# A change to a kernel

A Trainium2 kernel in raw Bass. Each change is traced through the code before it is run; then its result is given, and at the end why.

## The inputs

From the reference program:

~~~python
kernel_name = 'mk_decoder_preln_d1_seqx_r8_6ad89b'
~~~

The reference program's inputs, by name, type and shape:

~~~text
x: float32 [16, 128, 256]
ctx_2048: float32 [16, 128, 256]
L0_attn_q_a_w: float32 [256, 192]
L0_attn_q_a_ln_w: float32 [192]
L0_attn_q_b_w: float32 [192, 6144]
L0_attn_kv_a_w: float32 [256, 128]
L0_attn_kv_a_ln_w: float32 [64]
L0_attn_kv_b_w: float32 [64, 8192]
L0_attn_o_w: float32 [4096, 256]
L0_xattn_time_decay: float32 [256]
L0_xattn_time_first: float32 [256]
L0_ffn_Wr: float32 [256, 8]
L0_ffn_Wg: float32 [8, 256, 176]
L0_ffn_Wu: float32 [8, 256, 176]
L0_ffn_Wd: float32 [8, 176, 256]
L0_ffn_Sg: float32 [256, 704]
L0_ffn_Su: float32 [256, 704]
L0_ffn_Sd: float32 [704, 256]
L0_ffn_Wsg: float32 [256, 1]
~~~

## The kernel

This version passes the check below. Parts that the changes do not touch are left out, as marked.

~~~python
# ... lines 1 to 6 stand in the diff
BF16 = mybir.dt.bfloat16
ALU = mybir.AluOpType
ACT = mybir.ActivationFunctionType
AX = mybir.AxisListType
B, S, D = 16, 128, 256
TOK = B * S
KT = D // 128
CH = 512
NCH = TOK // CH
BC = CH // S
NH, QLR, KVLR, DR, DN, DV = 32, 192, 64, 64, 128, 128
QR2 = QLR - 128
HG = 4
NG = NH // HG
# ... lines 21 to 24 left out
FF = E * FE + FS
FT = -(-FF // 128)
NR = E + 1
NEG = -1e38
SEG = S + 1
# ... lines 30 to 42 stand in the diff
MW_SLOTS = (6, 7, 8, 10)
WO_SLOTS = (2, 3)
PIECE = 2 * FF // 4
PIECES = ([("d", 0, a, 4, 128) for a in range(0, FT - 1, 4)] + [("d", 0, FT - 1, 1, FF - 128 * (FT - 1))]
          + [("gu", k, a, PIECE, 128) for k in range(KT) for a in range(0, 2 * FF, PIECE)])
EARLY = len([q for q in PIECES if q[0] == "d"])
STAGES = 3
def fw(f):
    return min(128, FF - 128 * f)
class Linked:
    def __init__(self, eng, sem):
        self.eng, self.sem, self.base, self.made = eng, sem, 0, 0
    def start(self, base):
        self.base, self.made = base, 0
    def link(self, result):
        result.then_inc(self.sem, 1)
        self.made += 1
        self.eng.wait_ge(self.sem, self.base + self.made)
def decoder_program(nc, xT_d, ctx_d, td_d, tf_d, qaw_d, qaln_d, kvw_d, kvln_d, head_d, wr_d,
                    wgu_d, wd_d, rope_d, mask_d, ident_d, low_d, sel_d, out_d):
    stack = ExitStack()
    with stack:
        def sem(name):
            return stack.enter_context(nc.semaphore(name))
        def sb(ctx, name, shape, dt=F32):
            return ctx.enter_context(nc.sbuf_tensor(name, shape, dt))
        x = sb(stack, "x", [128, KT, TOK])
# ... lines 70 to 77 left out
        xw = sb(stack, "xw", [128, KT, WT])
        sqw = sb(stack, "sqw", [128, KT, WT])
# ... lines 80 to 85 left out
        qq, e1, e2 = (sb(stack, n, [128, SEGS, S]) for n in ("qq", "e1", "e2"))
# ... lines 87 to 93 left out
        att = ExitStack()
# ... lines 95 to 100 left out
        qn1h = sb(att, "qn1h", [128, TOK], F32R)
        qn1l = sb(att, "qn1l", [128, TOK], F32R)
        qn2 = sb(att, "qn2", [128, TOK], F32R)
        ka = sb(att, "ka", [128, TOK])
        ckv = sb(att, "ckv", [128, B, KVLR + 1])
        raw_m = sb(att, "raw_m", [128, HG, MCOL])
        raw_v = sb(att, "raw_v", [128, HG, VCOL])
        mwh = sb(att, "mwh", [128, HG, 2, 128], F32R)
        mwl = sb(att, "mwl", [128, HG, 2, 128], F32R)
# ... lines 110 to 121 left out
        qaw = sb(att, "qaw", [128, KT, 128 + 2 * QR2])
# ... lines 123 to 133 left out
        ffn = ExitStack()
        wguh = sb(ffn, "wguh", [128, KT, 2 * FF], F32R)
        wgul = sb(ffn, "wgul", [128, KT, 2 * FF], F32R)
        sel = sb(ffn, "sel", [2 * NR, FT * 128], F32R)
# ... lines 138 to 140 left out
        staging = ExitStack()
        selraw = sb(staging, "selraw", [2 * NR, FT * 128])
# ... lines 143 to 147 left out
        wdh = sb(ffn, "wdh", [128, FT, D], F32R)
        wdl = sb(ffn, "wdl", [128, FT, D], F32R)
        stage = sb(ffn, "stage", [128, STAGES, PIECE])
        ffn.close()
        x_in = [sem(f"x_in{t}") for t in range(NCH)]
        ident_in, w_in, const_in, raw_m_in, raw_v_in, v_in, sel_in, out_done = (sem(n) for n in (
            "ident_in", "w_in", "const_in", "raw_m_in", "raw_v_in", "v_in", "sel_in", "out_done"))
        stage_in = [sem(f"stage_in{i}") for i in range(STAGES)]
        const_set = sem("const_set")
        cast_set = sem("cast_set")
        (pmean_done, pxc_done, psq_done, pvar_done, pstat_set, prinv_set, lvar_done, lstat_set, lrinv_set, pr_done, pxn_done, qproj_done, kproj_done,
         qsquares_set, ksquares_set, raw_set, qr_done, qn_set, kr_done, ckn_set, keys_set, ckvT_done, ckv_set) = (
            sem(n) for n in ("pmean_done", "pxc_done", "psq_done", "pvar_done", "pstat_set", "prinv_set",
                             "lvar_done", "lstat_set", "lrinv_set", "pr_done",
                             "pxn_done", "qproj_done", "kproj_done", "qsquares_set", "ksquares_set", "raw_set",
                             "qr_done", "qn_set", "kr_done", "ckn_set", "keys_set", "ckvT_done", "ckv_set"))
        prep_chain = sem("prep_chain")
        mw_done, mwh_set, mwl_set, rot_set, wo_done, woh_set, wol_set = (sem(n) for n in (
            "mw_done", "mwh_set", "mwl_set", "rot_set", "wo_done", "woh_set", "wol_set"))
        qp_done, qs_set, qu_set, qcos_set, q_set = (sem(n) for n in (
            "qp_done", "qs_set", "qu_set", "qcos_set", "q_set"))
        s_done, max_done, p_done, pT_done, pT_set, pv_done, o_done, oT_done, oTh_set, oTl_set = (
            sem(n) for n in ("s_done", "max_done", "p_done", "pT_done", "pT_set", "pv_done",
                             "o_done", "oT_done", "oTh_set", "oTl_set"))
        rsum_set, y_done, y_added = sem("rsum_set"), sem("y_done"), sem("y_added")
        piece_h, sel_set = sem("piece_h"), sem("sel_set")
        piece_l = [sem("piece_l0"), sem("piece_l1")]
        decay_exp, wkv_ready = sem("decay_exp"), sem("wkv_ready")
        mean_done, xc_done, sq_done, var_done, stat_set, rinv_set, r_done, xn_done = (sem(n) for n in (
            "mean_done", "xc_done", "sq_done", "var_done", "stat_set", "rinv_set", "r_done", "xn_done"))
        (kp_set, ww_set, pp_set, qmax_set, d1_set, d2_set, d3_set, d4_set, e1b_set, e2b_set, e1_set, e2_set, g_set, states_set, e2v_set,
         e1a_set, n_set, wkv_done) = (
            sem(n) for n in ("kp_set", "ww_set", "pp_set", "qmax_set", "d1_set", "d2_set", "d3_set", "d4_set", "e1b_set", "e2b_set", "e1_set",
                             "e2_set", "g_set", "states_set", "e2v_set", "e1a_set", "n_set", "wkv_done"))
        hh_set, hl_set, logit_done, lmax_set, lexp_set, cw_set, cT_done, cT_set = (sem(n) for n in (
            "hh_set", "hl_set", "logit_done", "lmax_set", "lexp_set", "cw_set", "cT_done", "cT_set"))
        primed = (gate_done, up_done, share_done, silu_done, mix_done, prod_done, acth_set, actl_set,
# ... lines 185 to 191 stand in the diff
        WO_BANK, MW_BANK = Y_BANK, Y_BANK + 1
        G_BANK, U_BANK, C_BANK, Z_BANK, W_BANK = 0, 2, 4, 5, 7
        def bank(i):
            return ps[:, i, :]
        def toks(t):
            return bass.ds(t * CH, CH)
        def f32(ap):
            return ap.bitcast(F32)
# ... lines 200 to 203 left out
        def wtoks(w):
            return bass.ds(w * WT, WT)
        def held(w):
            return bass.ds((w % (2 * WAVES)) * WT, WT)
        def over_k(ap):
            return ap.unsqueeze(1).to_broadcast([ap.shape[0], KT, ap.shape[-1]])
        def now(eng, s, value):
            if not (isinstance(value, int) and value <= 0):
                eng.wait_ge(s, value)
        def over_groups(eng, body):
            body(0, True, False)
            with eng.Fori(1, NG - 1) as gi:
                body(gi, False, False)
            body(NG - 1, False, True)
        NORM_COLS, LATENT_COLS = slice(0, BC), slice(BC, 3 * BC)
        def wave_part(c, step):
            return WAVES * (c + 1) + step // PARTS, step % PARTS
# ... lines 221 to 224 left out
        def rotated(j):
            return raw_m[:, j, MCOL - 2 * DR:].rearrange("p (a c) -> p a c", a=2)
# ... lines 227 to 238 left out
        def _(sp):
            sp.dma_start(x[:, :, toks(0)], xT_d[:, :, toks(0)]).then_inc(x_in[0], 16)
            sp.dma_start(ident[:, :], ident_d).then_inc(ident_in, 16)
            for dst, src in ((qaw[:, :, :], qaw_d), (kvw[:, :, :], kvw_d), (lnw[:, 0:2], qaln_d),
                             (lnw[0:KVLR, 2:3], kvln_d), (rope[:, :, :], rope_d)):
                sp.dma_start(dst, src).then_inc(w_in, 16)
            for t in range(1, NCH):
                sp.dma_start(x[:, :, toks(t)], xT_d[:, :, toks(t)]).then_inc(x_in[t], 16)
            for dst, src in ((maskf[:, :], mask_d), (td[:, :], td_d),
                             (tf[:, :], tf_d), (wr[:, :, :], wr_d),
                             (low[:, :, :], low_d)):
                sp.dma_start(dst, src).then_inc(const_in, 16)
            def load_m(gi):
                sp.dma_start(raw_m[:, :, :].rearrange("p a b -> p (a b)"),
                             head_d[bass.ds(gi, 1), :, 0:HG * MCOL].rearrange("a p n -> (a p) n")
                             ).then_inc(raw_m_in, 16)
# ... lines 255 to 260 left out
            with sp.Fori(1, NG) as gi:
                sp.wait_ge(mw_done, gi * HG)
# ... lines 263 to 270 left out
            def load_piece(n):
# ... lines 272 to 275 left out
                if kind == "gu":
                    src, dst = wgu_d[128 * k:128 * k + 128, a:a + w], stage[:, n % STAGES, 0:w]
                else:
                    src = wd_d[128 * a:128 * a + rows * w, :].rearrange("(f p) n -> p f n", p=rows)
                    dst = stage[0:rows, n % STAGES, 0:w * D].rearrange("p (f n) -> p f n", n=D)
                sp.dma_start(dst, src).then_inc(stage_in[n % STAGES], 16)
            for n in range(EARLY + STAGES):
                load_piece(n)
            for w in range(1, WAVES):
                sp.wait_ge(wkv_done, w)
                load_v_wave(w)
            sp.wait_ge(y_added, KT * NG * NCH)
# ... lines 288 to 290 left out
            with sp.Fori(0, NCH - 1) as c:
                for i in range(WAVES):
                    w = WAVES * (c + 1) + i
# ... lines 294 to 301 left out
        def _(pool):
# ... lines 303 to 321 left out
            def rot_parts(head, j):
                pool.wait_ge(mwh_set, head + 1)
                pool.tensor_tensor(mwl[:, j, :, KVLR:], rotated(j), f32(mwh[:, j, :, KVLR:]), ALU.subtract
                                   ).then_inc(rot_set, 1)
            def times_sine(job):
                pool.wait_ge(qs_set, job + 1)
                now(pool, q_set, job)
# ... lines 329 to 334 left out
            def inverse_deviation(w, i):
                pool.wait_ge(stat_set, 2 * w + i + 1)
                pool.tensor_tensor(rinv[:, :], stat[:, :], power[:, 0:WB], ALU.pow).then_inc(rinv_set, 1)
            def pool_part(w, part):
                if part in (1, 12):
                    inverse_deviation(w, part // 12)
                elif part == 3:
                    before, after = pp[:, :, 0:S], pp[:, :, 1:]
                    pool.wait_ge(pp_set, w + 1)
                    pool.tensor_tensor(e1b[:, :, 1:], before, after, ALU.subtract).then_inc(d1_set, 1)
                    pool.tensor_tensor(e2b[:, :, 1:], kp[:, :, 1:], after, ALU.subtract).then_inc(d2_set, 1)
                elif part == 6:
# ... lines 347 to 353 stand in the diff
                elif part == 8:
                    pool.wait_ge(e1_set, w + 1)
                    pool.wait_ge(states_set, w + 1)
                    pool.tensor_tensor(g[:, :, 1:], e1[:, :, :], aa[:, :, 0:S], ALU.mult).then_inc(e1a_set, 1)
                elif part == 9:
                    pool.wait_ge(e1a_set, w + 1)
                    pool.tensor_tensor(g[:, :, 1:], g[:, :, 1:], v[:, :, :], ALU.add).then_inc(n_set, 1)
                elif part == 14:
                    pool.wait_ge(hh_set, w + 1)
                    pool.tensor_tensor(hl[:, :, held(w)], xw[:, :, :], f32(hh[:, :, held(w)]), ALU.subtract
                                       ).then_inc(hl_set, 1)
            def low_piece(n):
                raw, hi, lo = piece(n)
                pool.wait_ge(piece_h, n + 1)
                pool.tensor_tensor(lo, raw, f32(hi), ALU.subtract).then_inc(piece_l[0], 1)
            def pool_group(gi, first, last):
                for k in range(QUADS):
# ... lines 371 to 375 left out
                    if last:
                        if k < EARLY:
                            low_piece(k)
                        for part in QUAD_PARTS.get(k, ()):
                            pool_part(0, part)
            over_groups(pool, pool_group)
            for n, (w, part) in enumerate(BETWEEN):
                pool_part(w, part)
                if EARLY + n < len(PIECES) and not by_dve(EARLY + n):
                    low_piece(EARLY + n)
            def pool_chunk(c, waves):
                for f in range(FT):
                    w, n = fw(f), FT * c + f + 1
                    if waves:
                        pool_part(*wave_part(c, 2 * f))
                    pool.wait_ge(acth_set, n + 1)
                    pool.tensor_tensor(actl[0:w, f % 3, :], act_t[0:w, f % 2, :], f32(acth[0:w, f % 3, :]),
                                       ALU.subtract).then_inc(actl_set, 1)
                    if waves:
                        pool_part(*wave_part(c, 2 * f + 1))
            over_chunks(pool, pool_chunk)
        @block.vector
# ... lines 398 to 403 stand in the diff
                dve.tensor_tensor(xc[:, t % 2, :, :], x[:, :, toks(t)], over_k(bank(NORM_BANK)), ALU.subtract
                                  ).then_inc(pxc_done, 1)
            def query_latent(t):
                dve.wait_ge(raw_set, t + 1)
# ... lines 408 to 413 left out
                dve.tensor_tensor(qn1l[:, toks(t)], pt1[:, :], f32(qn1h[:, toks(t)]), ALU.subtract)
                low_rows = qn2[QR2:, toks(t)]
                link(dve.tensor_tensor(low_rows, pt2[QR2:, :], f32(low_rows), ALU.subtract))
                dve.sem_inc(qn_set, 1)
            def key_latent(t):
                dve.wait_ge(kr_done, t + 1)
                now(dve, ckvT_done, t)
# ... lines 421 to 429 left out
            def statistic(src, cols, ready, done, t):
                dve.wait_ge(ready, t + 1)
                dve.tensor_tensor(pstat[:, cols], src[:, cols], epsr[:, cols], ALU.add).then_inc(done, 1)
# ... lines 433 to 436 left out
                                  ).then_inc(pxn_done, 1)
            center_chunk(0)
            norm_chunk(0)
# ... lines 440 to 445 stand in the diff
                    norm_chunk(u + 1)
                if u:
                    query_latent(u - 1)
# ... lines 449 to 455 left out
            dve.memset(wdec[:, :, 0:1], NEG)
            dve.memset(kp[:, :, 0:1], NEG)
            dve.memset(e1b[:, :, 0:1], 0.0)
# ... lines 459 to 469 stand in the diff
                                  ).then_inc(wol_set, 1)
            def take_query(job, m):
                par = m // HG % 2
                dve.wait_ge(qs_set, job + 1)
                now(dve, s_done, HG * (m // HG) - HG + job - m)
# ... lines 475 to 481 left out
            def negative_max(n, m):
                dve.wait_ge(s_done, n + 1)
                now(dve, p_done, n - 1)
# ... lines 485 to 487 left out
            def normalise(n):
# ... lines 489 to 492 left out
                now(dve, oT_done, n)
# ... lines 494 to 496 left out
            def outputs_low(n, m):
                par, b = m // BC % 2, m % BC
                dve.wait_ge(oTh_set, n + 1)
                dve.tensor_tensor(oTl[:, par, :, b * S:b * S + S],
                                  bank(OT_BANK)[:, 0:NP * S].rearrange("p (a s) -> p a s", a=NP),
                                  f32(oTh[:, par, :, b * S:b * S + S]), ALU.subtract).then_inc(oTl_set, 1)
            def add_outputs(it, c):
                for m in range(KT):
# ... lines 505 to 512 stand in the diff
            negative_max(0, 0)
            wave = Linked(dve, wave_chain)
            def flat(a):
                return a[:, :, :].rearrange("p a b -> p (a b)")
            def ktile(a, k):
                return a[:, WB * k:WB * (k + 1), :]
            def over_e(ap):
                return ap.unsqueeze(2).to_broadcast([128, WB, E])
            def center(w, i):
                now(dve, hl_set, w)
                dve.wait_ge(mean_done, 2 * w + i + 1)
                dve.tensor_tensor(xw[:, :, :], x[:, :, wtoks(w)], over_k(bank(W_BANK)[:, 0:WT]), ALU.subtract
                                  ).then_inc(xc_done, 1)
            def variance(w, i):
                dve.wait_ge(var_done, 2 * w + i + 1)
                dve.tensor_scalar(stat[:, :], bank(W_BANK)[:, 0:WB], LN_EPS, None, ALU.add).then_inc(stat_set, 1)
            def running_maximum(w):
                dve.wait_ge(r_done, 2 * w + 1)
                for k in range(KT):
                    last = dve.tensor_tensor(ktile(kp, k)[:, :, 1:], by_b(xw[:, k, :]), by_b(bank(W_BANK)[:, 0:WT]),
# ... lines 533 to 536 left out
            def output_maximum(w):
                dve.wait_ge(ww_set, w + 1)
                dve.wait_ge(pp_set, w + 1)
                dve.tensor_tensor(qq[:, :, :], e2[:, :, :], pp[:, :, 0:S], ALU.max).then_inc(qmax_set, 1)
                dve.wait_ge(qmax_set, w + 1)
                dve.tensor_tensor(e1[:, :, :], pp[:, :, 0:S], qq[:, :, :], ALU.subtract).then_inc(d3_set, 1)
# ... lines 543 to 549 left out
            def denominator(w):
                dve.wait_ge(e1_set, w + 1)
                dve.wait_ge(e2_set, w + 1)
                wave.link(dve.tensor_tensor(qq[:, :, :], e1[:, :, :], bb[:, :, 0:S], ALU.mult))
                wave.link(dve.tensor_tensor(qq[:, :, :], qq[:, :, :], e2[:, :, :], ALU.add))
            def add_wkv(w):
                dve.wait_ge(n_set, w + 1)
                wave.link(dve.tensor_tensor(e1[:, :, :], g[:, :, 1:], qq[:, :, :], ALU.mult))
                for k in range(KT):
                    xs = by_b(x[:, k, wtoks(w)])
                    last = dve.tensor_tensor(xs, xs, ktile(e1, k), ALU.add)
                last.then_inc(wkv_done, 1)
            def logits(w):
# ... lines 563 to 566 left out
                dve.tensor_tensor(pr[:, :, :], lg[:, :, 0:E], over_e(rt[:, 0, :]), ALU.subtract).then_inc(lmax_set, 1)
            def choose(w):
# ... lines 569 to 584 left out
                dve.tensor_tensor(cwp[:, :, NR:], cw[:, :, :], f32(cwp[:, :, 0:NR]), ALU.subtract).then_inc(cw_set, 1)
            def dve_part(w, part):
                if part == 0:
                    wave.start(LINKS * w)
                if part in (0, 11):
                    center(w, part // 11)
                elif part in (1, 12):
                    variance(w, part // 12)
                elif part == 2:
                    running_maximum(w)
                elif part == 3:
                    output_maximum(w)
                elif part == 4:
                    dve.tensor_tensor(e2[:, :, :], e2[:, :, :], qq[:, :, :], ALU.subtract).then_inc(d4_set, 1)
# ... lines 599 to 608 stand in the diff
                elif part == 13:
                    dve.wait_ge(r_done, 2 * w + 2)
                    dve.tensor_tensor(xw[:, :, :], xw[:, :, :], over_k(bank(W_BANK)[:, 0:WT]), ALU.mult
                                      ).then_inc(xn_done, 1)
                elif part == 14:
                    logits(w)
                elif part == 15:
                    choose(w)
                    assert wave.made == LINKS, wave.made
            def dve_group(gi, first, last):
                for k in range(QUADS):
# ... lines 620 to 636 left out
                    if k in MW_SLOTS and not last:
                        j = MW_SLOTS.index(k)
                        mw_low(HG * gi + HG + j, j)
                    if last:
                        for part in QUAD_PARTS.get(k, ()):
                            dve_part(0, part)
            over_groups(dve, dve_group)
            normalise(NG * QUADS - 1)
            outputs_low(NG * QUADS - 1, QUADS - 1)
            add_outputs(NG * NCH - 1, NCH - 1)
            def low_piece(n):
                raw, hi, lo = piece(n)
                dve.wait_ge(piece_h, n + 1)
                dve.tensor_tensor(lo, raw, f32(hi), ALU.subtract).then_inc(piece_l[1], 1)
            for n, (w, part) in enumerate(BETWEEN):
                dve_part(w, part)
# ... lines 653 to 656 left out
            def dve_chunk(c, waves):
                for f in range(FT):
                    w, n, free = fw(f), FT * c + f + 1, FT * c + max(f - 1, 0) + 1
                    part = act_t[0:w, f % 2, :]
                    if waves:
                        dve_part(*wave_part(c, 2 * f))
                    dve.wait_ge(up_done, n + 1)
                    dve.wait_ge(silu_done, n + 1)
# ... lines 665 to 675 stand in the diff
                                      ).then_inc(z_added, 1)
# ... lines 677 to 682 stand in the diff
                act.activation(sq[:, :, :], xc[:, t % 2, :, :], ACT.Square).then_inc(psq_done, 1)
            square_chunk(0)
# ... lines 685 to 690 stand in the diff
                    now(act, lvar_done, u)
                    act.wait_ge(qproj_done, u + 1)
                    act.activation(sqp[:, 0:2, :], ps[:, P_BANK:P_BANK + 2, :], ACT.Square).then_inc(qsquares_set, 1)
                    act.activation(raw[:, u % 2, 0:2, :], ps[:, P_BANK:P_BANK + 2, :], ACT.Copy)
                if u >= 2:
                    t = u - 2
                    act.wait_ge(ckvT_done, t + 1)
                    act.activation(ckv[:, BC * t:BC * (t + 1), 0:KVLR],
                                   bank(RQ_BANK)[:, 0:BC * KVLR].rearrange("p (b c) -> p b c", c=KVLR), ACT.Copy
                                   ).then_inc(ckv_set, 1)
                if u < NCH:
                    act.wait_ge(kproj_done, u + 1)
                    act.activation(sqp[:, 2, :], bank(P_BANK + 2), ACT.Square).then_inc(ksquares_set, 1)
                    act.activation(raw[:, u % 2, 2:4, :], ps[:, P_BANK + 2:P_BANK + 4, :], ACT.Copy
                                   ).then_inc(raw_set, 1)
            act.wait_ge(ident_in, 16)
            act.wait_ge(const_in, 16 * 5)
# ... lines 708 to 719 stand in the diff
                act.activation(woh[:, j, :], bank(WO_BANK)[:, 0:D], ACT.Copy).then_inc(woh_set, 1)
            def exponentials(n, m):
                act.wait_ge(max_done, n + 1)
                now(act, pT_done, n - 1)
# ... lines 724 to 727 left out
            def probs_out(n):
                act.wait_ge(pT_done, n + 1)
                now(act, pv_done, n)
                act.activation(pT[:, :, :].rearrange("p h q -> p (h q)"), bank(PT_BANK), ACT.Copy
                               ).then_inc(pT_set, 1)
            def outputs_high(n, m, it):
                par, b = m // BC % 2, m % BC
                act.wait_ge(oT_done, n + 1)
                now(act, y_done, KT * (it - 1))
                act.activation(oTh[:, par, :, b * S:b * S + S],
                               bank(OT_BANK)[:, 0:NP * S].rearrange("p (a s) -> p a s", a=NP), ACT.Copy
                               ).then_inc(oTh_set, 1)
            def swap_halves(job):
                half = DR // 2
                act.wait_ge(qp_done, job + 1)
# ... lines 743 to 750 stand in the diff
            def square(w, i):
                act.wait_ge(xc_done, 2 * w + i + 1)
                act.activation(sqw[:, :, :], xw[:, :, :], ACT.Square).then_inc(sq_done, 1)
            def exp_of(a, ready, done, w):
                act.wait_ge(ready, w + 1)
                act.activation(a, a, ACT.Exp).then_inc(done, 1)
            def act_part(w, part):
                if part in (0, 11):
                    square(w, part // 11)
                elif part == 3:
                    act.wait_ge(kp_set, w + 1)
                    for k in range(KT):
                        rows = slice(WB * k, WB * (k + 1))
                        last = act.activation(e2[:, rows, :], kp[:, rows, 1:], ACT.Identity, bias=tf[:, k:k + 1])
                    last.then_inc(ww_set, 1)
                elif part == 5:
                    act.wait_ge(d1_set, w + 1)
                    for k in range(KT):
                        a = e1b[:, WB * k:WB * (k + 1), 1:]
                        last = act.activation(a, a, ACT.Exp, bias=td[:, k:k + 1])
                    last.then_inc(e1b_set, 1)
                    exp_of(e2b[:, :, 1:], d2_set, e2b_set, w)
                    exp_of(e1[:, :, :], d3_set, e1_set, w)
                    exp_of(e2[:, :, :], d4_set, e2_set, w)
                elif part == 13:
                    act.wait_ge(xn_done, w + 1)
                    act.activation(hh[:, :, held(w)], xw[:, :, :], ACT.Copy).then_inc(hh_set, 1)
                elif part == 14:
                    act.wait_ge(lmax_set, w + 1)
                    act.activation(pr[:, :, :], pr[:, :, :], ACT.Exp)
                    act.activation(lg[:, :, E], lg[:, :, E], ACT.Exp, scale=-1.0).then_inc(lexp_set, 1)
                elif part == 16:
                    act.wait_ge(cT_done, w + 1)
                    act.activation(cT[:, held(w)], bank(W_BANK)[0:2 * NR, 0:WT], ACT.Copy).then_inc(cT_set, 1)
            def high_piece(n):
                raw, hi, _ = piece(n)
                act.wait_ge(stage_in[n % STAGES], 16 * (n // STAGES + 1))
                act.activation(hi, raw, ACT.Copy).then_inc(piece_h, 1)
            def act_group(gi, first, last):
                for k in range(QUADS):
# ... lines 791 to 801 left out
                    if k in MW_SLOTS and not last:
                        j = MW_SLOTS.index(k)
                        mw_high(HG * gi + HG + j, j, QUADS * gi + QUADS - HG + j + 1)
                    if last:
                        if k < EARLY:
                            high_piece(k)
                        for part in QUAD_PARTS.get(k, ()):
                            act_part(0, part)
            act.wait_ge(wkv_ready, 1)
            over_groups(act, act_group)
            outputs_high(NG * QUADS - 1, QUADS - 1, NG * NCH - 1)
            for n, (w, part) in enumerate(BETWEEN):
                act_part(w, part)
                if EARLY + n < len(PIECES):
                    if n == 0:
                        act.wait_ge(y_added, KT * NG * NCH)
                    high_piece(EARLY + n)
            def act_chunk(c, waves):
                for f in range(FT):
                    w, n, free = fw(f), FT * c + f + 1, FT * c + max(f - 1, 0) + 1
                    act.wait_ge(gate_done, n + 1)
                    act.wait_ge(mix_done, free)
                    act.activation(act_s[0:w, f % 2, :], bank(G_BANK + f % 2)[0:w, :], ACT.Silu).then_inc(silu_done, 1)
                    if waves:
                        act_part(*wave_part(c, 2 * f))
                    act.wait_ge(down_done, FT * c + max(f - 2, 0) + 1)
                    act.wait_ge(prod_done, n + 1)
                    act.activation(acth[0:w, f % 3, :], act_t[0:w, f % 2, :], ACT.Copy).then_inc(acth_set, 1)
                    if waves:
                        act_part(*wave_part(c, 2 * f + 1))
            over_chunks(act, act_chunk)
        @block.tensor
        def _(pe):
            def mm(out, lhsT, rhs, start, stop, **kw):
                return pe.matmul(out, lhsT, rhs, start=start, stop=stop, **kw)
            def mm3(out, wh, wl, rh, rl, start=True, stop=True):
                mm(out, wh, rh, start, False)
                mm(out, wh, rl, False, False)
                return mm(out, wl, rh, False, stop)
            def mean_of(out, src):
# ... lines 842 to 847 stand in the diff
                mean_of(bank(NORM_BANK), lambda k: x[:, k, toks(t)]).then_inc(pmean_done, 1)
            def mean_squares(out, b, parts):
                for i, (src, w) in enumerate(parts):
                    last = mm(out[:, b:b + 1], src[:, b * S:(b + 1) * S], w, i == 0, i == len(parts) - 1)
# ... lines 852 to 857 left out
            def latent_squares(t):
                now(pe, lstat_set, t)
# ... lines 860 to 862 left out
                for b in range(BC):
                    mean_squares(out, b, [(sqp[:, 0, :], meanl_w[:, 0:1]), (sqp[0:QR2, 1, :], meanl_w[0:QR2, 0:1])])
                    last = mean_squares(out[:, BC:], b, [(sqp[0:KVLR, 2, :], meanl_w[0:KVLR, 1:2])])
                last.then_inc(lvar_done, 1)
            def spread_chunk(out, col):
                for b in range(BC):
                    last = mm(out[:, b * S:(b + 1) * S], prinv[:, col + b:col + b + 1].to_broadcast([128, 128]),
                              ident[:, :], True, True)
                return last
            def project(u, weights, i):
                for j in range(2):
                    for k in range(KT):
                        last = mm(bank(P_BANK + i + j), weights[:, k, 128 * j:128 * (j + 1)], xc[:, u % 2, k, :],
# ... lines 876 to 882 left out
            variances_chunk(0)
            pe.wait_ge(ident_in, 16)
            spread_norm(0)
            pe.wait_ge(w_in, 16 * 5)
# ... lines 887 to 892 stand in the diff
                    project(u, qaw, 0).then_inc(qproj_done, 1)
                if u >= 2:
                    t = u - 2
                    pe.wait_ge(ckn_set, t + 1)
# ... lines 897 to 905 left out
                if 0 < u <= NCH:
                    pe.wait_ge(lrinv_set, u)
                    now(pe, ckv_set, u - 1)
                    spread_chunk(bank(RQ_BANK), BC).then_inc(qr_done, 1)
                    now(pe, ckn_set, u - 1)
                    spread_chunk(bank(RK_BANK), 2 * BC).then_inc(kr_done, 1)
                if u + 1 < NCH:
# ... lines 913 to 927 stand in the diff
                now(pe, y_added, KT * projected)
                for a in range(2):
                    last = mm(bank(WO_BANK)[a * KVLR:(a + 1) * KVLR, 0:D], raw_v[:, 2 * j + a, 0:KVLR],
                              raw_v[:, 2 * j + a, KVLR:], True, True)
                last.then_inc(wo_done, 1)
            def queries(job, m, gi):
                c, j = m // HG % NCH, m % HG
                pe.wait_ge(mwl_set, HG * gi + j + 1)
                pe.wait_ge(rot_set, HG * gi + j + 1)
                now(pe, qcos_set, job)
                out = bank(Q_BANK)
                mm3(out, mwh[:, j, 0, :], mwl[:, j, 0, :], qn1h[:, toks(c)], qn1l[:, toks(c)], True, False)
                mm(out, mwh[:, j, 1, :], qn2[:, toks(c)], False, False)
                mm(out, mwl[0:QR2, j, 1, :], qn2[0:QR2, toks(c)], False, True).then_inc(qp_done, 1)
            def scores(n, m, jobs):
                par, b = m // BC % 2, m % BC
                key = bass.ds((m % QUADS) * S, S)
                now(pe, p_done, n - 1)
                pe.wait_ge(q_set, jobs)
                out = bank(S_BANK + m % 2)
                mm(out, identb[:, :], maskb[:, :].unsqueeze(1).to_broadcast([128, HG, S]), True, True)
                for j in range(HG):
                    part = out[:, j * S:(j + 1) * S]
                    last = mm(part, qa[:, par, j, b * S:(b + 1) * S], ka[:, key], False, True,
                              skip_group_check=True)
                last.then_inc(s_done, 1)
            def transpose_probs(n, m):
                pe.wait_ge(p_done, n + 1)
                now(pe, pT_set, n)
# ... lines 957 to 959 left out
            def weigh_values(n, m):
                pe.wait_ge(pT_set, n + 1)
                now(pe, o_done, n)
                for j in range(HG):
                    last = mm(bank(PV_BANK)[:, j * (KVLR + 1):(j + 1) * (KVLR + 1)], pT[:, j, :],
                              ckv[:, m % QUADS, :], True, True)
                last.then_inc(pv_done, 1)
            def transpose_outputs(n):
                pe.wait_ge(o_done, n + 1)
                now(pe, oTl_set, n)
# ... lines 970 to 973 left out
            def project_outputs(it, par, gi, heads, wave_read=None, wave_count=0):
                pe.wait_ge(oTl_set, BC * (it + 1))
                pe.wait_ge(wol_set, NP * (gi + 1))
                pe.wait_ge(mwl_set, heads)
                for m in range(KT):
                    now(pe, y_added, KT * (it - 1) + m + 1)
                    if wave_read is not None and m == W_BANK - Y_BANK:
                        pe.wait_ge(wave_read, wave_count)
                    cols = slice(128 * m, 128 * (m + 1))
                    for a in range(NP):
                        last = mm3(bank(Y_BANK + m), woh[:, a, cols], wol[:, a, cols], oTh[:, par, a, :],
                                   oTl[:, par, a, :], a == 0, a == NP - 1)
                    last.then_inc(y_done, 1)
            pe.wait_ge(ckv_set, NCH)
# ... lines 988 to 995 stand in the diff
            def variances(w, i):
                pe.wait_ge(sq_done, 2 * w + i + 1)
                for b in range(WB):
                    for k in range(KT):
                        last = mm(bank(W_BANK)[:, b:b + 1], sqw[:, k, b * S:(b + 1) * S], mean_w[:, 0:1],
                                  k == 0, k == KT - 1)
                last.then_inc(var_done, 1)
            def spread(w, i):
                pe.wait_ge(rinv_set, 2 * w + i + 1)
                for b in range(WB):
                    last = mm(bank(W_BANK)[:, b * S:(b + 1) * S], rinv[:, b:b + 1].to_broadcast([128, 128]),
                              ident[:, :], True, True)
                last.then_inc(r_done, 1)
            def pe_part(w, part):
                if part in (0, 11):
                    if part == 0:
                        now(pe, cT_set, w)
                        if isinstance(w, int) and w == 0:
                            pe.wait_ge(y_added, KT * (NG - 1) * NCH + KT)
                    else:
                        pe.wait_ge(wkv_done, w + 1)
                    mean_of(bank(W_BANK)[:, 0:WT], lambda k: x[:, k, wtoks(w)]).then_inc(mean_done, 1)
                elif part in (1, 12):
                    variances(w, part // 12)
                elif part in (2, 13):
                    spread(w, part // 13)
                elif part == 14:
                    pe.wait_ge(xn_done, w + 1)
                    for b in range(WB):
                        for k in range(KT):
                            last = mm(bank(W_BANK)[:, b * NR:(b + 1) * NR], xw[:, k, b * S:(b + 1) * S], wr[:, k, :],
                                      k == 0, k == KT - 1)
                    last.then_inc(logit_done, 1)
                elif part == 16:
# ... lines 1030 to 1034 left out
            def pe_group(gi, first, last):
                for k in range(QUADS):
# ... lines 1037 to 1042 left out
                    if k % BC == 1 and (k > 1 or not first):
# ... lines 1044 to 1046 left out
                        project_outputs(it, (k // BC + 1) % 2, gi if k > 1 else gi - 1, HG * (gi + 1) + absorbed, *in_use)
# ... lines 1048 to 1050 left out
                    projected = NCH * gi + (k - 1) // BC
                    if k in WO_SLOTS:
                        j = WO_SLOTS.index(k)
                        absorb_outputs(NP * gi + j, j, gi, projected)
                    if k in MW_SLOTS and not last:
                        j = MW_SLOTS.index(k)
                        absorb_queries(HG * gi + HG + j, j, gi + 1, projected)
                    if last:
                        for part in QUAD_PARTS.get(k, ()):
# ... lines 1060 to 1066 stand in the diff
            for engine in range(2):
                pe.wait_ge(piece_l[engine], lows(len(PIECES), engine))
            pe.wait_ge(piece_h, len(PIECES))
            pe.wait_ge(sel_set, 1)
# ... lines 1071 to 1076 left out
            def share(f, c):
                mm(bank(C_BANK), sel[:, 128 * f:128 * (f + 1)], cT[:, bass.ds((c % 2) * CH, CH)], True, True
                   ).then_inc(share_done, 1)
            def down(n, f, share_free=None):
                w = fw(f)
                pe.wait_ge(actl_set, n + 1)
                for m in range(KT):
                    if m == KT - 1 and share_free is not None:
                        pe.wait_ge(prod_done, share_free)
                    cols = slice(128 * m, 128 * (m + 1))
                    last = mm3(bank(Z_BANK + m), wdh[0:w, f, cols], wdl[0:w, f, cols], acth[0:w, f % 3, :],
                               actl[0:w, f % 3, :], f == 0, f == FT - 1)
                last.then_inc(down_done, 1)
            def banks_free(n, f):
                pe.wait_ge(mix_done, n - f + max(f - 1, 0))
            def pe_chunk(c, waves):
                for f in range(FT):
                    w, n = fw(f), FT * c + f + 1
                    if f == 0:
                        pe.wait_ge(hl_set, WAVES * (c + 1))
                    if f < FT - 1:
# ... lines 1098 to 1101 left out
                    if waves:
                        pe_part(*wave_part(c, 2 * f))
# ... lines 1104 to 1106 left out
                    if f == FT - 2:
                        banks_free(n + 1, f + 1)
                    if f == 2:
                        pe.wait_ge(z_added, KT * c + 1)
                    if f == 0:
                        pe.wait_ge(cT_set, WAVES * (c + 1))
# ... lines 1113 to 1122 stand in the diff
    ang = np.arange(S, dtype=np.float32)[None, :] * inv[:, None]
    cos, sin, one = np.cos(ang), np.sin(ang), np.ones((DR, S), np.float32)
    sc = np.float32(SCALE)
    rope = np.stack([np.concatenate([one, cos, cos]), np.concatenate([one, -sin, sin]),
                     np.concatenate([one, cos * sc, cos * sc]), np.concatenate([one, -sin * sc, sin * sc])], 1)
    expert = np.concatenate([np.repeat(np.arange(E), FE), np.full(FS, E), np.full(FT * 128 - FF, -1)])
# ... lines 1129 to 1134 left out
def kernel(x, ctx_2048, L0_attn_q_a_w, L0_attn_q_a_ln_w, L0_attn_q_b_w, L0_attn_kv_a_w, L0_attn_kv_a_ln_w,
           L0_attn_kv_b_w, L0_attn_o_w, L0_xattn_time_decay, L0_xattn_time_first, L0_ffn_Wr, L0_ffn_Wg,
           L0_ffn_Wu, L0_ffn_Wd, L0_ffn_Sg, L0_ffn_Su, L0_ffn_Sd, L0_ffn_Wsg):
    import concourse.bacc as bacc
    from concourse.bass_utils import run_bass_kernel_spmd
    def feature_major(a):
        return np.asarray(a).reshape(TOK, KT, 128).transpose(2, 1, 0)
# ... lines 1142 to 1147 left out
    qb = qb.reshape(QLR, NH, DN + DR)
    kvb = kvb.reshape(KVLR, NH, DN + DV)
# ... lines 1150 to 1152 left out
    vo = np.concatenate([kvb[:, :, DN:].transpose(2, 1, 0), ow.reshape(NH, DV, D).transpose(1, 0, 2)], 2)
    def by_group(a):
        return a.reshape(128, NG, -1).transpose(1, 0, 2)
# ... lines 1156 to 1158 left out
    given = [
# ... lines 1160 to 1165 left out
        ("head", np.concatenate([by_group(m), by_group(vo)], 2)),
# ... lines 1167 to 1177 left out
    args.append(nc.dram_tensor("out", (128, KT, TOK), F32, kind="ExternalOutput").ap())
# ... lines 1179 to 1181 left out
~~~

## The check

Each version is built for the chip and then run in the instruction-level simulator with its race detector on. The run must end, and the outputs must be finite and agree with the reference within bounds. A version can fail by a data race, a semaphore race, a deadlock, NaN or inf, wrong values, a read of memory that it has not written, or a refusal by the build. The simulator fills memory that was never written with NaN and refuses most reads of bytes that still belong to an earlier tile.

## Change 1, to the kernel above

~~~diff
--- before.py
+++ after.py
@@ -1,6 +1,6 @@
 import concourse.bass as bass
 from concourse import mybir
-from contextlib import ExitStack, contextmanager
+from contextlib import ExitStack
 import numpy as np
 F32 = mybir.dt.float32
 F32R = mybir.dt.float32r
@@ -30,13 +30,12 @@
 LN_EPS, RMS_EPS = 1e-5, 1e-6
 WT = 256
 WB = WT // S
-NW = TOK // WT
 WAVES = CH // WT
 SEGS = KT * WB
 PARTS = 17
-QUAD_PARTS = {6: (0,), 7: (1,), 8: (2,), 9: (3, 4), 10: (5,), 11: (6,), 12: (7,), 13: (8, 9), 14: (10,), 15: (11,)}
-BETWEEN = [(0, part) for part in range(12, PARTS)] + [(w, part) for w in range(1, WAVES) for part in range(PARTS)]
 LINKS = 17
+QUAD_PARTS = {6: (0,), 7: (1,), 8: (2,), 9: (3, 4), 10: (5,), 11: (6,), 12: (7, 8), 13: (9, 10), 14: (11,), 15: (12,)}
+BETWEEN = [(0, part) for part in range(13, PARTS)] + [(w, part) for w in range(1, WAVES) for part in range(PARTS)]
 MCOL = 128 + 2 * QR2 + KVLR + 2 * DR
 VCOL = KVLR + D
 LEAD = 6
@@ -185,7 +184,6 @@
                   down_done, z_added) = [
             sem(n) for n in ("gate_done", "up_done", "share_done", "silu_done", "mix_done",
                              "prod_done", "acth_set", "actl_set", "down_done", "z_added")]
-        primed_set = sem("primed_set")
         wave_chain = sem("wave_chain")
         NORM_BANK, LSTAT_BANK, RK_BANK, RQ_BANK, P_BANK = 0, 1, 2, 3, 4
         S_BANK, PT_BANK, PV_BANK, OT_BANK, Q_BANK, Y_BANK = 0, 2, 3, 4, 5, 6
@@ -347,7 +345,6 @@
                     pool.wait_ge(v_in, 16 * (w + 1))
                     pool.wait_ge(e2b_set, w + 1)
                     pool.tensor_tensor(g[:, :, 1:], e2b[:, :, 1:], v[:, :, :], ALU.mult).then_inc(g_set, 1)
-                elif part == 7:
                     pool.wait_ge(e2_set, w + 1)
                     pool.wait_ge(g_set, w + 1)
                     pool.tensor_tensor(v[:, :, :], e2[:, :, :], v[:, :, :], ALU.mult).then_inc(e2v_set, 1)
@@ -398,6 +395,11 @@
         def _(dve):
             linked = Linked(dve, prep_chain)
             link = linked.link
+            def mw_low(head, j, src=bank(MW_BANK)):
+                dve.wait_ge(mwh_set, head + 1)
+                dve.tensor_tensor(mwl[:, j, :, 0:KVLR],
+                                  src[:, 0:2 * KVLR].rearrange("p (a c) -> p a c", a=2),
+                                  f32(mwh[:, j, :, 0:KVLR]), ALU.subtract).then_inc(mwl_set, 1)
             def center_chunk(t):
                 dve.wait_ge(pmean_done, t + 1)
                 now(dve, kproj_done, t - 1)
@@ -440,6 +442,10 @@
             for u in range(NCH + 1):
                 if u:
                     statistic(bank(LSTAT_BANK), LATENT_COLS, lvar_done, lstat_set, u - 1)
+                if u == NCH:
+                    for j in range(HG):
+                        mw_low(j, j, bank(P_BANK + j))
+                if u:
                     dve.wait_ge(w_in, 16 * 5)
                 if u + 1 < NCH:
                     center_chunk(u + 1)
@@ -459,11 +465,6 @@
             dve.memset(e2b[:, :, 0:1], 0.0)
             link(dve.memset(g[:, :, 0:1], 0.0))
             dve.sem_inc(wkv_ready, 1)
-            def mw_low(head, j):
-                dve.wait_ge(mwh_set, head + 1)
-                dve.tensor_tensor(mwl[:, j, :, 0:KVLR],
-                                  bank(MW_BANK)[:, 0:2 * KVLR].rearrange("p (a c) -> p a c", a=2),
-                                  f32(mwh[:, j, :, 0:KVLR]), ALU.subtract).then_inc(mwl_set, 1)
             def wo_low(pair, j):
                 dve.wait_ge(woh_set, pair + 1)
                 dve.tensor_tensor(wol[:, j, :], bank(WO_BANK)[:, 0:D], f32(woh[:, j, :]), ALU.subtract
@@ -505,8 +506,6 @@
                     dve.wait_ge(y_done, KT * it + m + 1)
                     dve.tensor_tensor(x[:, m, toks(c)], x[:, m, toks(c)], bank(Y_BANK + m), ALU.add
                                       ).then_inc(y_added, 1)
-            for j in range(HG):
-                mw_low(j, j)
             for job in range(LEAD - 1):
                 take_query(job, job)
                 add_sine(job, job)
@@ -599,10 +598,10 @@
                 elif part == 6:
                     denominator_state(w)
                     denominator(w)
-                elif part == 7:
+                elif part == 8:
                     numerator_state(w)
-                elif part in (8, 9):
-                    half = ktile(qq, part - 8)
+                elif part in (7, 9):
+                    half = ktile(qq, part // 9)
                     wave.link(dve.reciprocal(half, half))
                 elif part == 10:
                     add_wkv(w)
@@ -665,11 +664,11 @@
                     dve.wait_ge(actl_set, free)
                     dve.tensor_tensor(part, act_s[0:w, f % 2, :], bank(U_BANK + f % 2)[0:w, :], ALU.mult
                                       ).then_inc(mix_done, 1)
+                    if waves:
+                        dve_part(*wave_part(c, 2 * f + 1))
                     dve.wait_ge(share_done, n + 1)
                     dve.wait_ge(mix_done, n + 1)
                     dve.tensor_tensor(part, part, bank(C_BANK)[0:w, :], ALU.mult).then_inc(prod_done, 1)
-                    if waves:
-                        dve_part(*wave_part(c, 2 * f + 1))
                 dve.wait_ge(down_done, FT * (c + 1) + 1)
                 for m in range(KT):
                     dve.tensor_tensor(x[:, m, toks(c)], x[:, m, toks(c)], bank(Z_BANK + m), ALU.add
@@ -677,6 +676,12 @@
             over_chunks(dve, dve_chunk)
         @block.scalar
         def _(act):
+            def mw_high(head, j, freed, src=bank(MW_BANK)):
+                act.wait_ge(mw_done, head + 1)
+                now(act, qp_done, freed)
+                act.activation(mwh[:, j, :, 0:KVLR],
+                               src[:, 0:2 * KVLR].rearrange("p (a c) -> p a c", a=2), ACT.Copy)
+                act.activation(mwh[:, j, :, KVLR:], rotated(j), ACT.Copy).then_inc(mwh_set, 1)
             def square_chunk(t):
                 act.wait_ge(pxc_done, t + 1)
                 now(act, pvar_done, t)
@@ -685,6 +690,9 @@
             for u in range(NCH + 2):
                 if u + 1 < NCH:
                     square_chunk(u + 1)
+                if u == NCH:
+                    for j in range(HG):
+                        mw_high(j, j, 0, bank(P_BANK + j))
                 if u < NCH:
                     now(act, keys_set, u - 1)
                     now(act, qn_set, u - 1)
@@ -708,12 +716,6 @@
             act.activation(maskb[:, :], maskf[:, :], ACT.Copy)
             act.activation(identb[:, :], ident[:, :], ACT.Copy).then_inc(cast_set, 1)
             act.activation(td[:, :], td[:, :], ACT.Exp).then_inc(decay_exp, 1)
-            def mw_high(head, j, freed):
-                act.wait_ge(mw_done, head + 1)
-                now(act, qp_done, freed)
-                act.activation(mwh[:, j, :, 0:KVLR],
-                               bank(MW_BANK)[:, 0:2 * KVLR].rearrange("p (a c) -> p a c", a=2), ACT.Copy)
-                act.activation(mwh[:, j, :, KVLR:], rotated(j), ACT.Copy).then_inc(mwh_set, 1)
             def wo_high(pair, j, freed):
                 act.wait_ge(wo_done, pair + 1)
                 now(act, y_done, freed)
@@ -743,8 +745,6 @@
                 now(act, qu_set, job)
                 act.activation(qs[KVLR:KVLR + half, :], bank(Q_BANK)[KVLR + half:, :], ACT.Copy)
                 act.activation(qs[KVLR + half:, :], bank(Q_BANK)[KVLR:KVLR + half, :], ACT.Copy).then_inc(qs_set, 1)
-            for j in range(HG):
-                mw_high(j, j, 0)
             for job in range(LEAD):
                 swap_halves(job)
             exponentials(0, 0)
@@ -842,6 +842,16 @@
                 for k in range(KT):
                     last = mm(out, mean_w[:, :], src(k), k == 0, k == KT - 1)
                 return last
+            def absorb_queries(head, j, gi, projected, out=bank(MW_BANK)):
+                pe.wait_ge(raw_m_in, 16 * (gi + 1))
+                if not isinstance(gi, int) or gi > 0:
+                    pe.wait_ge(mwl_set, head)
+                now(pe, y_added, KT * projected)
+                keys = raw_m[:, j, 128 + 2 * QR2:128 + 2 * QR2 + KVLR]
+                for a in range(2):
+                    last = mm(out[:, a * KVLR:(a + 1) * KVLR],
+                              raw_m[:, j, 128 * a:128 * (a + 1)], keys, True, True)
+                last.then_inc(mw_done, 1)
             def means(t):
                 pe.wait_ge(x_in[t], 16)
                 now(pe, pxn_done, t)
@@ -887,6 +897,10 @@
             for u in range(NCH + 2):
                 if u + 1 < NCH:
                     means(u + 1)
+                if u == NCH:
+                    pe.wait_ge(raw_set, NCH)
+                    for j in range(HG):
+                        absorb_queries(j, j, 0, 0, bank(P_BANK + j))
                 if u < NCH:
                     pe.wait_ge(pxn_done, u + 1)
                     now(pe, raw_set, u)
@@ -913,15 +927,6 @@
                     spread_norm(u + 1)
                 if u < NCH:
                     latent_squares(u)
-            def absorb_queries(head, j, gi, projected):
-                pe.wait_ge(raw_m_in, 16 * (gi + 1))
-                now(pe, mwl_set, head)
-                now(pe, y_added, KT * projected)
-                keys = raw_m[:, j, 128 + 2 * QR2:128 + 2 * QR2 + KVLR]
-                for a in range(2):
-                    last = mm(bank(MW_BANK)[:, a * KVLR:(a + 1) * KVLR],
-                              raw_m[:, j, 128 * a:128 * (a + 1)], keys, True, True)
-                last.then_inc(mw_done, 1)
             def absorb_outputs(pair, j, gi, projected):
                 pe.wait_ge(raw_v_in, 16 * (gi + 1))
                 now(pe, wol_set, pair)
@@ -988,8 +993,7 @@
             pe.wait_ge(keys_set, NCH)
             pe.wait_ge(raw_set, NCH)
             pe.wait_ge(cast_set, 1)
-            for j in range(HG):
-                absorb_queries(j, j, 0, 0)
+            pe.wait_ge(mwl_set, HG)
             for job in range(LEAD):
                 queries(job, job, 0)
             scores(0, 0, HG)
@@ -1060,7 +1064,7 @@
                             pe_part(0, part)
             over_groups(pe, pe_group)
             transpose_outputs(NG * QUADS - 1)
-            project_outputs(NG * NCH - 1, (NCH - 1) % 2, NG - 1, NH, xc_done, 2)
+            project_outputs(NG * NCH - 1, (NCH - 1) % 2, NG - 1, NH, stat_set, 2)
             pe.wait_ge(y_added, KT * NG * NCH)
             for w, part in BETWEEN:
                 pe_part(w, part)
@@ -1113,10 +1117,11 @@
                     if f >= 2:
                         down(n - 2, f - 2, n)
                     share(f, c)
+                    if f == FT - 1:
+                        down(n - 1, f - 1)
                     if waves:
                         pe_part(*wave_part(c, 2 * f + 1))
-                for f in (FT - 2, FT - 1):
-                    down(FT * c + f + 1, f)
+                down(FT * (c + 1), FT - 1)
             over_chunks(pe, pe_chunk)
 def _tables():
     inv = (1.0 / np.float32(10000.0) ** (np.arange(0, DR, 2, dtype=np.float32) / np.float32(DR))).astype(np.float32)
~~~

### Trace

1. The hunks in order.
- Imports and constants: `contextmanager`, `NW` go; QUAD_PARTS merges parts (7, 8), shifts 10 to 12; BETWEEN starts at part 13 for wave 0.
- `primed_set` semaphore goes.
- Pool: part 7's work joins part 6.
- DVE: `mw_low` moves up with a `src`; at u == NCH it runs for four heads on banks P_BANK + j; the old loop goes. Reciprocal halves move to parts 7 and 9, `numerator_state` to 8.
- `dve_chunk`: odd wave part now precedes the product with share.
- ACT: `mw_high` moves, runs at u == NCH; old loop goes.
- PE: `absorb_queries` moves, runs at u == NCH after `raw_set >= NCH`; `mwl_set >= HG` replaces the loop; the last `project_outputs` waits `stat_set` 2; `down(n - 1, f - 1)` moves before the odd part.

2. Constants: TOK = 2048, CH = 512, NCH = 4, BC = 4, KT = 2, WT = 256, WB = 2, WAVES = 2, HG = 4, NG = 8. P_BANK = 4, so the new banks are 4 to 7; MW_BANK is 7. `2 * KVLR` is 128 columns, inside one 2 KiB bank. PE, DVE and ACT may touch PSUM; no GpSimd operand is added there.

3. Are banks 4 to 7 free at u = 4? Last users are projections of chunk 3, read by ACT into sqp and raw. The PE line `pe.wait_ge(raw_set, NCH)` waits 4; raw_set comes from the last ACT copy, of banks 6 and 7, queued after the copies of banks 4 and 5. ScalarE is strict FIFO, and the earlier reads of banks 4 and 5 have completed before that copy's increment. `now(pe, raw_set, u)` already frees all four banks for the next projection on this same count, so the same reach is used. DVE reads `raw` in SBUF, not these banks. Closed by that wait.

4. Does the prologue order deadlock? PE at u = 4: waits raw_set 4 (ACT u = 3), absorbs four heads with `raw_m_in` 16 (first load, needs nothing visible), `gi` = 0 skips mwl_set. It then does the u = 4 work: u >= 2 with t = 2 waits ckn_set 3, and 0 < 4 <= 4 waits lrinv_set 4. ACT at u = 4: mw_high for four heads on mw_done 1 to 4, then t = 2 waits ckvT_done 3. DVE at u = 4: statistic for t = 3 on lvar_done 4, issued by PE at the end of u = 3; then mw_low waits mwh_set 1 to 4, then query_latent and key latent. PE's mw_done depends on raw_m_in 16 and raw_set 4; ACT at u = 3 waits `keys_set` 2 and `qn_set` 2, produced by DVE at earlier u. ACT reaches u = 4 and does not wait on DVE's u = 4. DVE's u = 4 waits on ACT's mwh_set, whose inputs are PE's mw_done. No cycle.

5. Could lvar_done 4 need ACT work after mw_high? Its squares come from qsquares_set and ksquares_set at u = 3. No.

6. `now(act, qp_done, 0)` emits nothing, as value 0 is skipped. `now(pe, y_added, 0)` likewise. In the group loop `gi` passed is gi + 1: for gi = 0, 1, so mwl_set is waited; for Fori gi it is not an int, so waited. Same waits as before for all heads from 4 up. For gi = 0 the four heads use different banks and different `mwl[:, j]`, so skipping `mwl_set, head` is safe.

7. Reuse of banks 4 to 7 after. OT_BANK 4, Q_BANK 5, Y_BANK 6 and 7: PE's `pe.wait_ge(mwl_set, HG)` precedes queries into bank 5, and the last DVE read completes before. ACT's read precedes DVE's by mwh_set. But mwh_set sits on ACT's rotated copy, after the PSUM copy; bank 4 + j is then read by DVE while ACT may be reading the next bank. Between ACT's PSUM read and DVE's read of one bank: the increment is on the following ACT instruction, the arrangement the old mw_high also had. FIFO completion stands as there. What lands between u = 4 and bank use: do u = 4, 5 PE lines write banks 4 to 7? `spread_chunk` uses RQ 3 and RK 2; the key transposes go to RQ per the ACT read. Lines 897 to 905 are left out, unchanged, and the ckvT result is read from RQ_BANK.

8. Memory aliasing: raw_m, mwh, mwl sit in `att`; the prologue's qaw appears later, near line 122, and may overlay another stack. Does mwh share bytes with qaw or xc, sqp? raw_m, mwh, mwl, qn and ka are all listed in `att` ahead of it, and qn1h and ka are written in the prologue too, so the prologue's tensors can overlay only what follows. The exact structure at lines 110 to 133 is left out. mwh and mwl are declared with raw_m, which the DMA fills early, and with ckv, which the prologue writes, so no overlap with live prologue buffers is shown.

9. rot_parts on Pool waits mwh_set; queries wait rot_set. Pool's calls are in unseen lines, unchanged. Fine. `sp.wait_ge(mw_done, gi * HG)` and its unseen neighbours count unchanged values.

10. mw_low's semaphore order: `dve.wait_ge(mwh_set, head+1)`; the Linked counter is not touched. mwl_set totals 4 before the group loop, as before.

11. The wave: Pool's part 6 now does g, then waits e2_set and g_set, and writes v. e2_set comes from ACT part 5; denominators read e2 on DVE, not v. DVE `numerator_state` at part 8 follows denominators and reciprocal half 0. It presumably waits g_set; Pool issues that in part 6. states_set is consumed at Pool part 8; DVE's part 8 supplies it. LINKS: the links are the same set reordered; `wave.made == LINKS` still 17, since made is cumulative. `part // 9` gives 0 for 7 and 1 for 9, both halves once. qq half 0 reciprocal needs denominator's link from part 6, which is waited. add_wkv at part 10 follows both.

12. Does numerator_state scan need something before Pool's part 8 or conversely? QUAD 12 is (7, 8): Pool's part 8 waits states_set from DVE part 8 in the same quad; Pool's low work lies before (k < EARLY). DVE part 8 needs g_set from Pool quad 11. No cycle. Quad 13 holds (9, 10): Pool n_set, DVE add_wkv.

13. Parts 11 and 12 move to quads 14 and 15. At 14 PE `mean_of` into W_BANK 7 waits wkv_done 1, and DVE center reads it. At 15 PE variances, DVE variance (stat_set 2), Pool rinv. Y writes to bank 7 must not overtake: the project at k = 13 uses the unseen `in_use`, whose lines 1044 to 1046 are unchanged. At k = 13 (13 % 4 == 1) the previous wave reader was r_done's consumers: parts 2 then kp read, all before. Part 11 was at quad 15 before, so k = 13 precedes it either way; now part 11 sits at 14, still after k = 13. The tail `project_outputs` with `stat_set, 2` covers variance's DVE read of W_BANK in part 12. Is mean's read over? xc_done 2 precedes sq_done, var_done, stat_set. Closed.

14. Does the tail deadlock? stat_set 2 needs DVE part 12 at quad 15, before DVE's tail `add_outputs`, which waits y_done. Fine. After, spread part 13 writes bank 7 after `y_added` total. In the tail, var_done and stat_set order it too. Part 11's x at wave 0 needs y_added for chunk 0 and wkv, unchanged.

15. FFN: DVE odd part before prod. PE at trip f: share(f) then `down(n - 1, f - 1)` only at f = FT - 1, then the odd part. down(n-1) waits actl_set for f - 1, needing prod, acth and actl of f - 1: DVE's prod(f - 1) follows its odd part 2(f - 1) + 1, whose PE side was issued at trip f - 1. Pool actl(f - 1) precedes Pool odd part of f - 1. ACT's acth(f - 1) precedes its odd part. No cycle with the odd part at f. DVE's odd part at f waits on PE's odd part at f, after share and down; these need nothing from DVE prod(f).

16. At f, does DVE's odd part wait on ACT or Pool odd parts? ACT's odd part at f follows acth(f), which waits prod_done n + 1; DVE's prod(f) now follows DVE's odd part. A DVE part that needs its own part's ACT output would cycle. Odd steps vary: step = 2f + 1 maps to part step % 17, so with WAVES = 2, steps 0 to 33: wave 0 odd parts 1, 3, ..., 15; step 17 is wave 1 part 0, then even parts 2, 4, ..., 16 at odd steps. Part 3 (odd): DVE output_maximum waits `ww_set, w + 1`, which ACT raises in its part 3. ACT's part 3 sits after `act.wait_ge(prod_done, n + 1)` of the same f = 1. DVE's prod at f = 1 is queued behind output_maximum. That is a cycle: DVE waits ww_set, ACT waits prod_done, and prod_done comes only from DVE afterwards.

17. Check real trips: c = 0, wave 2, f = 1: `wave_part(0, 3)` is (2, 3) for all engines. ww_set is raised only in `act_part` part 3: needs 3, stands at 2 after waves 0 and 1. ACT at f = 1: even part 2 does nothing, then `prod_done` wait for n + 1 = 3, primed 1 plus products. DVE emits product f = 0 (count 2) only, then blocks on ww_set 3. Product f = 1 never issues. Nothing else increments prod_done, unless the hidden ACT/Pool lines matter, and act_chunk is printed whole. Waves are true in the Fori over `NCH - 1`; FT must give 17 steps pairs, and f = 1 exists.

18. Forecast: the prologue move closes by raw_set and mwl_set; the DVE hunk in the FFN closes a certain cycle at c = 0, f = 1 between ww_set and prod_done on every schedule. The run stops waiting.

Verdict before the run: it deadlocks (chance of passing: 4 in 100).

### Result

The version deadlocked.

~~~text
DeadlockException: Deadlock detected!
simulate(): machine quiescent with 42 timeline(s) still parked — deadlock:
  core 0 I-1952: parked on SemWait { wait: SyncWait { sync_type: semaphore, id: 181, ant_name: Some("ww_set"), wait_mode: sem_ge_reg, wait_value: None, wait_reg: Some("DVE_tmp_1941") }, receive_overhead_ns: 11 }
  core 0 I-3538: parked on SemWait { wait: SyncWait { sync_type: semaphore, id: 211, ant_name: Some("prod_done"), wait_mode: sem_ge_reg, wait_value: None, wait_reg: Some("Activation_tmp_3531") }, receive_overhead_ns: 8 }
  core 0 I-495: parked on SemWait { wait: SyncWait { sync_type: semaphore, id: 212, ant_name: Some("acth_set"), wait_mode: sem_ge_reg, wait_value: None, wait_reg: Some("Pool_tmp_492") }, receive_overhead_ns: 35 }
  core 0 I-6166: parked on SemWait { wait: SyncWait { sync_type: semaphore, id: 211, ant_name: Some("prod_done"), wait_mode: sem_ge_reg, wait_value: None, wait_reg: Some("PE_tmp_6163") }, receive_overhead_ns: 29 }
[cut]
~~~

## Trying a fix

Steps 16 and 17 found this: I-1952 is the vector wait on ww_set, and I-3538 is ACT's wait on prod_done, each owed by the other. Pool on acth_set (I-495) and PE on prod_done (I-6166) follow. The product must again precede DVE's odd part.

~~~diff
--- before.py
+++ after.py
@@ -665,9 +665,9 @@
                     dve.tensor_tensor(part, act_s[0:w, f % 2, :], bank(U_BANK + f % 2)[0:w, :], ALU.mult
                                       ).then_inc(mix_done, 1)
-                    if waves:
-                        dve_part(*wave_part(c, 2 * f + 1))
                     dve.wait_ge(share_done, n + 1)
                     dve.wait_ge(mix_done, n + 1)
                     dve.tensor_tensor(part, part, bank(C_BANK)[0:w, :], ALU.mult).then_inc(prod_done, 1)
+                    if waves:
+                        dve_part(*wave_part(c, 2 * f + 1))
                 dve.wait_ge(down_done, FT * (c + 1) + 1)
                 for m in range(KT):
~~~

With the product queued first, ACT's prod_done wait is met and its odd part can raise ww_set. PE issues share(f) before its own odd part, so the product owes nothing to that part. The early down(n - 1, f - 1) needs only the low part of trip f - 1. No count changes. The remaining risk is a race in the later FFN trips or in the moved wave parts that the stop hid; that weighs little. Chance of passing: 91 in 100.

The patched version passed the check.

The pass confirms that giving the product back its place before DVE's odd part ends the wait cycle; the patched version was not run on a chip. The patch cures the fault, but takes back the whole `dve_chunk` hunk, so that part's place ahead of the share product is given up. "must again precede" is too strong: by the printed waits, ACT's odd part could instead run before its `prod_done` wait. The other hunks passed together, none tested alone.

## Why change 1 failed

The Trainium skill's page "PSUM — Partial Sum Buffer" gives ScalarE and VectorE strict first-in, first-out queues, so nothing behind either blocked wait can run and this cycle cannot clear. In the kernel before the change, DVE made its product before the odd part, so ACT could reach its own. A chip would hang likewise, since the cycle needs no timing (not run).

The trace in hindsight. The forecast was right. Steps 16 and 17 decided it. Step 15's "No cycle with the odd part at f" holds for the PE order that it weighs and is false if read for every engine; step 16 supplies the missing pair. The counts of step 17 follow from the printed waits if `prod_done` is primed to 1, which is done in lines not printed. The registers in the message hide the values, so its trip is likely; the cycle itself is reported. Steps 7, 8, 11 and 12 rest partly on left-out lines: the bank writers, the overlay of buffers and `numerator_state`. So do step 4 (the first load of `raw_m`), step 9 (Pool's calls of `rot_parts`) and step 13 (`in_use` and where DVE calls `add_outputs`); step 17 takes FT and the chunk loop from lines not printed. The pass of the patched version, which keeps the hunks outside `dve_chunk`, supports steps 3 to 14 in the simulator and settles nothing about the chip.

To carry over. When a change moves interleaved work ahead of a producing instruction on one engine, check every wait in that work for a signal that another engine raises only after waiting, directly or through further engines, for that product.
